# Causal attention, then two layers of windowed attention and gated feed-forward

A Trainium2 kernel in raw Bass, and a series of changes to it. Each change is traced through the code, then its result is given.

A first phase runs causal attention per batch, and `layers_phase` then runs two layers of rotary window attention and a gated feed-forward over 128 tiles, 8 windows for each of 16 layer-batches. Each engine issues its own software pipeline through `all_steps`: step w works on the tiles at lags -2 to 5, and integer batches are peeled around two `Fori` loops with a register index. The tensor engine does transposes and products, most of them three-pass, into shared PSUM banks such as `p_mix`, `p_wide`, `p_turn` and `p_val`. The scalar and vector engines read these banks to make high and low parts, probabilities, gates and sums, while Pool makes norms, rotary sums and residuals, and the sync engine moves rows. Explicit semaphores with one count per tile, head, group of heads, chunk or pair order every buffer between engines.

## The inputs

The reference program's inputs, by name, type and shape:

~~~text
L0_attn_x: float32 [8, 1024, 256]
L0_attn_wq: float32 [256, 64]
L0_attn_bq: float32 [64]
L0_attn_wk: float32 [256, 64]
L0_attn_bk: float32 [64]
L0_attn_wv: float32 [256, 64]
L0_attn_bv: float32 [64]
L0_attn_wo: float32 [64, 256]
L0_attn_bo: float32 [256]
L0_ffn_wqkv: float32 [2, 256, 1536]
L0_ffn_q_scale: float32 [2, 64]
L0_ffn_k_scale: float32 [2, 64]
L0_ffn_wo: float32 [2, 512, 256]
L0_ffn_ln_g: float32 [2, 256]
L0_ffn_ln_b: float32 [2, 256]
L0_ffn_w1: float32 [2, 256, 1364]
L0_ffn_b1: float32 [2, 1364]
L0_ffn_w2: float32 [2, 682, 256]
L0_ffn_b2: float32 [2, 256]
~~~

## The kernel

This version passes the check below. Parts that the changes do not touch are left out, as marked.

~~~python
from contextlib import ExitStack
import concourse.bass as bass
from concourse import mybir
ALU = mybir.AluOpType
ACT = mybir.ActivationFunctionType
AX = mybir.AxisListType
F32 = mybir.dt.float32
F32R = mybir.dt.float32r
P = 128
B = 8
S = 1024
NW = S // P
E = 256
KE = E // P
D = 64
H = 8
INNER = H * D
DEPTH = 2
HID = E * 4 * 2 // 3
HF = HID // P
HR = HID - HF * P
W1C = 2 * HF + 1
GR = 64
EPS = 1e-5
NORM_FLOOR = 1e-24
BIG = 3e38
MASK1 = 1e11
MASK2 = 1e24
O_QKV, O_WO = 0, KE * 3 * INNER
O_W1 = O_WO + (INNER // P) * E
O_W2 = O_W1 + KE * W1C * P
NWC = O_W2 + (HF + 1) * E
WCH = DEPTH * NWC // B
TABW = NW * 4 * D
ROWS = S + 1
PB1 = W1C
NPAR = E + 2 * KE + PB1
def post_norm_block(nc, x, wqk, wv, wo0, bqk, bvo, w_all, b2, par, tab_base, tab_scale, masks, cmask, eye, zrow, out):
    x_d = nc.dram_tensor("x_rows", [(DEPTH * B) * ROWS, E], F32).ap()
    mid_d = nc.dram_tensor("mid_rows", [B * ROWS, P], F32).ap()
    wh_d = nc.dram_tensor("w_high", [P, DEPTH * NWC], F32).ap()
    wl_d = nc.dram_tensor("w_low", [P, DEPTH * NWC], F32).ap()
    tab_d = nc.dram_tensor("rope_tables", [P, DEPTH * TABW], F32).ap()
# ... lines 44 to 46 left out
def need(engine, semaphore, value):
    if not isinstance(value, int) or value > 0:
        engine.wait_ge(semaphore, value)
def three_pass(pe, out, lhs, rhs, start, stop):
    (lh, ll), (rh, rl) = lhs, rhs
    pe.matmul(out, lh, rh, start=start, stop=False)
    pe.matmul(out, lh, rl, start=False, stop=False)
    return pe.matmul(out, ll, rh, start=False, stop=stop)
def attention_phase(nc, x, wqk, wv, wo0, bqk, bvo, w_all, tab_base, tab_scale, cmask, eye, zrow,
                    x_d, mid_d, wh_d, wl_d, tab_d):
    with ExitStack() as ctx:
        def sb(name, shape, dt=F32):
            return ctx.enter_context(nc.sbuf_tensor(name, shape, dt))
        def ps(name, shape):
            return ctx.enter_context(nc.psum_tensor(name, shape, F32))
        def sem(name):
            return ctx.enter_context(nc.semaphore(name))
# ... lines 64 to 116 left out
        CONSTS = 16 * (8 + DEPTH)
        def evacs(j):
            return (j + 1 + 3) // 4
        before = [sum(evacs(m) for m in range(j)) for j in range(NW + 1)]
        PER = before[NW]
# ... lines 122 to 166 left out
        def _(pool):
            pool.memset(half[:], -0.5).then_inc(s_half, 1)
            pool.wait_ge(s_half, 1)
            pool.wait_ge(consts_in, CONSTS)
            for layer in range(DEPTH):
                ins = pool.tensor_tensor(tabs[:, layer], tab[:],
                                         tsc[:, layer].unsqueeze(1).to_broadcast([P, NW, 4 * D]), ALU.mult)
            ins.then_inc(s_tab, 1)
            with pool.Fori(0, B // 2) as i:
                for par_ in range(2):
                    b = 2 * i + par_
                    pool.wait_ge(x_in[par_], 16 * i + 16)
                    pool.wait_ge(y_done, NW * b)
                    pool.tensor_tensor(x_bo[:], x_nat[:, par_],
                                       bvo_s[:, D:D + E].unsqueeze(1).to_broadcast([P, NW, E]), ALU.add)\
                        .then_inc(s_xbo, 1)
                    for j in range(NW):
                        pool.wait_ge(s_ve, NW * b + j + 1)
                        pool.tensor_tensor(rstd[:, j:j + 1], mv[:, j, 1:2], half[:], ALU.pow).then_inc(s_rstd, 1)
                        if j == 1:
                            pool.wait_ge(s_rawh, b + 1)
                            pool.wait_ge(w_out, 32 * b)
                            pool.tensor_tensor(raw_l[:], raw[:], raw_h[:].bitcast(F32), ALU.subtract)\
                                .then_inc(s_rawl, 1)
        @block.scalar
        def _(act):
            act.wait_ge(consts_in, CONSTS)
            act.activation(wqk_h[:], wqk_s[:], ACT.Copy).then_inc(s_ws, 1)
            act.activation(wv_h[:], wv_s[:], ACT.Copy).then_inc(s_ws, 1)
            with act.Fori(0, B // 2) as i:
                for par_ in range(2):
                    b = 2 * i + par_
                    for n in range(NW // 2):
                        act.wait_ge(p_xT, b * (NW // 2) + n + 1)
                        if n == 0:
                            act.wait_ge(p_v, b)
                        act.activation(xT_h[:, :, n * 256:(n + 1) * 256],
                                       turn[n % 2][:].rearrange("p (k t) -> p k t", k=KE), ACT.Copy).then_inc(h_xT, 1)
                    for n in range(2):
                        act.wait_ge(q_done, 2 * b + n + 1)
                        act.activation(kT[:, n * 512:(n + 1) * 512], score[0][D:2 * D, n * 512:(n + 1) * 512],
                                       ACT.Identity, bias=bqk_s[D:2 * D, 0:1]).then_inc(k_done, 1)
                    for j in range(NW):
                        nk = j + 1
                        act.wait_ge(s_low, NW * b + j + 1)
                        act.activation(prob[:, j % 2, 0:nk * P], prob[:, j % 2, 0:nk * P], ACT.Exp,
                                       bias=low[:, j:j + 1], scale=-1.0, accum_out=rsum[:, j:j + 1]).then_inc(s_exp, 1)
                        for n in range(evacs(j)):
                            c0, c1 = 4 * n, min(4 * n + 4, nk)
                            act.wait_ge(p_pT, PER * b + before[j] + n + 1)
                            act.activation(pT[:, j % 2, c0:c1, :],
                                           turn[(before[j] + n) % 2][:, 0:(c1 - c0) * P].rearrange("p (c t) -> p c t", t=P),
                                           ACT.Copy).then_inc(pT_done, 1)
                        if j == 0:
                            act.wait_ge(raw_in, 16 * b + 16)
                            act.wait_ge(w_out, 32 * b)
                            act.activation(raw_h[:], raw[:], ACT.Copy).then_inc(s_rawh, 1)
# ... lines 224 to 291 left out
        def _(pe):
            pe.wait_ge(consts_in, CONSTS)
            with pe.Fori(0, B // 2) as i:
                for par_ in range(2):
                    b = 2 * i + par_
                    pe.wait_ge(x_in[par_], 16 * i + 16)
                    for n in range(NW // 2):
                        if n == 0:
# ... lines 300 to 324 left out
                    pe.wait_ge(k_done, 2 * b + 2)
                    def scores(j):
                        nk = j + 1
                        if j >= 2:
                            pe.wait_ge(s_low, NW * b + j - 1)
                        for c in range(0, nk * P, 512):
                            w = min(512, nk * P - c)
                            ins = pe.matmul(score[j % 2][:, c:c + w], qT[:, j * P:(j + 1) * P], kT[:, c:c + w],
                                            start=True, stop=True)
                        ins.then_inc(p_s, 1)
                    def turn_probs(j):
                        nk = j + 1
                        pe.wait_ge(s_exp, NW * b + j + 1)
                        for n in range(evacs(j)):
                            m = before[j] + n
                            if m >= 2:
                                pe.wait_ge(pT_done, PER * b + m - 1)
                            for c in range(4 * n, min(4 * n + 4, nk)):
                                ins = pe.transpose(turn[m % 2][:, (c - 4 * n) * P:(c - 4 * n + 1) * P],
                                                   prob[:, j % 2, c * P:(c + 1) * P], ident[:])
                            ins.then_inc(p_pT, 1)
                    def values(j):
                        pe.wait_ge(pT_done, PER * b + before[j + 1])
                        if j == 0:
                            pe.wait_ge(v_done, b + 1)
                        else:
                            pe.wait_ge(z_done, NW * b + j)
                        for c in range(j + 1):
                            ins = pe.matmul(pz[:, 0:D], pT[:, j % 2, c, :], v[:, c, :], start=c == 0, stop=c == j)
                        ins.then_inc(p_z, 1)
# ... lines 355 to 358 left out
                    def project(j):
                        pe.wait_ge(zT_done, NW * b + j + 1)
                        pe.matmul(py[:, 0:E], zT[:, j % 2], wo_s[:], start=True, stop=True).then_inc(p_y, 1)
                    scores(0)
                    for j in range(NW):
# ... lines 364 to 373 left out
class Tile:
# ... lines 375 to 379 left out
    def done(self, per, more=0):
        return per * NW * self.i + per * self.off + more
    def slot(self, ring):
        return self.off % ring
    def uses(self, ring, more=0):
        return NW // ring * self.i + self.off // ring + more
    def is_number(self, n):
        return isinstance(self.i, int) and NW * self.i + self.off == n
TILES = DEPTH * B * NW
LAYER = B * NW
LAG_MAX = 5
class Step:
    def __init__(self, i, w, layer=None):
        self.i, self.w, self.layer = i, w, layer
        self.even = w % 2 == 0
    def tile(self, lag):
        off = self.w - lag
        if isinstance(self.i, int):
            g = NW * self.i + off
            return Tile(self.i, off, g // LAYER) if 0 <= g < TILES else None
        return Tile(self.i, off, self.layer)
def all_steps(engine, step, peel_last=False):
    last = DEPTH * B - (1 if peel_last else 0)
    for w in range(NW):
        step(Step(0, w))
    with engine.Fori(1, B) as i:
        for w in range(NW):
            step(Step(i, w, 0))
    for w in range(NW):
        step(Step(B, w))
    with engine.Fori(B + 1, last) as i:
        for w in range(NW):
            step(Step(i, w, 1))
    if peel_last:
        for w in range(NW):
            step(Step(last, w))
    for w in range(LAG_MAX):
        step(Step(DEPTH * B, w))
def layers_phase(nc, b2, par, masks, eye, x_d, mid_d, wh_d, wl_d, tab_d, out):
    with ExitStack() as ctx:
        def sb(name, shape, dt=F32):
            return ctx.enter_context(nc.sbuf_tensor(name, shape, dt))
        def ps(name, shape):
            return ctx.enter_context(nc.psum_tensor(name, shape, F32))
        def sem(name):
            return ctx.enter_context(nc.semaphore(name))
# ... lines 426 to 485 left out
        act_sq = [sem("act_q_squares"), sem("act_k_squares")]
        act_v, act_exp, act_pT = sem("act_v"), sem("act_exp"), sem("act_pT")
        act_gelu, act_gT = sem("act_gelu"), sem("act_gT_h")
        dve_qT, dve_kT, dve_xT, dve_oT, dve_hT = (sem(f"dve_{n}T_l") for n in ("q", "k", "x", "o", "h"))
        dve_least, dve_qr, dve_kr = sem("dve_least"), sem("dve_q_rope"), sem("dve_k_rope")
        dve_ss = [sem("dve_q_norms_sq"), sem("dve_k_norms_sq")]
        dve_rt = [sem("dve_q_clip"), sem("dve_k_clip")]
        dve_rinv, dve_o, dve_mid = sem("dve_rinv"), sem("dve_o"), sem("dve_mid")
        dve_mv, dve_hn, dve_hv = sem("dve_mean_var"), sem("dve_h_norm"), sem("dve_hT")
        dve_gt, dve_gT = sem("dve_gated"), sem("dve_gT_l")
        dve_x, dve_fmv, dve_out = sem("dve_x_new"), sem("dve_f_mean_var"), sem("dve_out")
        pool_half = sem("pool_half")
        pool_ve, pool_rstd, pool_fve, pool_frstd = (sem(f"pool_{n}") for n in ("ve", "rstd", "fve", "frstd"))
        pool_r1, pool_res = sem("pool_residual_part"), sem("pool_residual")
        pool_q, pool_ka, pool_k = (sem(f"pool_{n}") for n in ("q", "k_sum", "k"))
        pool_r = [sem("pool_q_inv_norm"), sem("pool_k_inv_norm")]
        block = ctx.enter_context(nc.Block())
        CONSTS = 16 * (3 + DEPTH)
        w_at = {"qkv": (O_QKV, O_WO), "wo": (O_WO, O_W1), "w1": (O_W1, O_W2), "w2": (O_W2, NWC)}
        def weight(name, chunks):
            a, b = w_at[name]
            return tuple(t[:, a:b].rearrange("p (k n) -> p k n", k=chunks) for t in (wh, wl))
# ... lines 508 to 511 left out
        def key_columns(t):
            own = t.slot(2)
            return slice(own * P, own * P + P) if t.first else slice(0, 2 * P)
        def pair_done(t, per, more=0):
            return per * (NW // 2) * t.i + per * (t.off // 2) + more
        @block.sync
        def _(sp):
# ... lines 519 to 526 left out
            def load_x(t):
                row = t.batch * ROWS + 1 + t.window * P
                n = t.slot(4)
                sp.dma_start(x_sb[:, n, 0:E], x_d[bass.ds(row, P), :]).then_inc(x_in[n], 16)
                sp.dma_start(x_sb[:, n, E:E + P], x_d[bass.ds(row - 1, P), P:E]).then_inc(x_in[n], 16)
            sp.dma_start(ident[:], eye).then_inc(consts_in, 16)
            load_x(Tile(0, 0, 0))
# ... lines 534 to 543 left out
            def step(st_):
                if st_.i is not None and isinstance(st_.i, int) and st_.i == B:
                    if st_.w == 0:
                        sp.wait_ge(pe_v, LAYER)
                        load_weights("qkv", 1)
                        sp.wait_ge(dve_qr, LAYER)
                        load_tables(1)
                    if st_.w == 2:
# ... lines 552 to 559 left out
                t = st_.tile(1)
# ... lines 561 to 564 left out
                t = st_.tile(3)
# ... lines 566 to 571 left out
                t = st_.tile(5)
# ... lines 573 to 576 left out
                t = st_.tile(2)
                if t:
                    sp.wait_ge(dve_mid, t.done(1, 1))
                    sp.dma_start(mid_d[bass.ds(mid_row(t), P), :], mid[:, t.slot(2), P:E])\
                        .then_inc(mid_out[t.slot(2)], 16)
                t = st_.tile(-2)
# ... lines 583 to 589 left out
                t = st_.tile(5)
# ... lines 591 to 602 left out
        def _(pool):
# ... lines 604 to 607 left out
            def step(st_):
                t = st_.tile(5)
# ... lines 610 to 615 left out
                t = st_.tile(3)
# ... lines 617 to 622 left out
                t = st_.tile(2)
                if t:
                    pool.wait_ge(dve_mid, t.done(1, 1))
                    need(pool, dve_x, t.done(1, -3))
                    n = t.slot(4)
                    if t.layer == 0:
                        pool.tensor_tensor(res[:, n], mid[:, t.slot(2)], b2_s[:, 0], ALU.add).then_inc(pool_res, 1)
                    else:
                        pool.tensor_tensor(res[:, n], mid[:, t.slot(2)], b2_s[:, 1], ALU.add).then_inc(pool_r1, 1)
                        pool.wait_ge(x1_in[t.slot(2)], 16 * t.uses(2, 1 - LAYER // 2))
                        pool.wait_ge(pool_r1, t.done(1, 1 - LAYER))
                        pool.tensor_tensor(res[:, n], res[:, n], x1[:, t.slot(2)], ALU.add).then_inc(pool_res, 1)
                t = st_.tile(0)
                if t:
                    slot = t.slot(2)
                    def inverse_norms(n):
                        heads = slice(n * H, (n + 1) * H)
                        pool.wait_ge(dve_rt[n], t.done(1, 1))
                        pool.tensor_tensor(r[:, slot, heads], rt[:, heads], half[:, heads], ALU.pow)\
                            .then_inc(pool_r[n], 1)
                    pool.wait_ge(dve_kr, t.done(1, 1))
                    pool.tensor_tensor(rope_a[:, 1], rope_a[:, 1], rope_b[:, 1], ALU.add).then_inc(pool_ka, 1)
                    inverse_norms(1)
                    pool.wait_ge(pool_r[1], t.done(1, 1))
                    pool.wait_ge(pool_ka, t.done(1, 1))
                    need(pool, pe_kT, t.done(1))
                    pool.tensor_tensor(kn[:].rearrange("p (h d) -> p h d", h=H), rope_a[:, 1],
                                       r[:, slot, H:2 * H].unsqueeze(2).to_broadcast([P, H, D]), ALU.mult)\
                        .then_inc(pool_k, 1)
                    pool.wait_ge(dve_qr, t.done(1, 1))
                    need(pool, pe_qT, t.done(1))
                    pool.tensor_tensor(qn[:].rearrange("p (h d) -> p h d", h=H), rope_a[:, 0], rope_b[:, 0], ALU.add)\
                        .then_inc(pool_q, 1)
                    inverse_norms(0)
            all_steps(pool, step)
        @block.scalar
        def _(act):
            act.wait_ge(consts_in, CONSTS)
            def step(st_):
                t, u = st_.tile(0), st_.tile(-1)
                def turned_x(u):
                    act.wait_ge(pe_xT, u.done(1, 1))
                    act.activation(xT_h[:], p_mix[:, 0:E].rearrange("p (k t) -> p k t", k=KE), ACT.Copy).then_inc(act_xT, 1)
                if t and t.is_number(0):
                    turned_x(t)
                a = st_.tile(1)
                if a:
                    act.wait_ge(pe_qT, a.done(1, 1))
                    act.activation(qT_h[:], p_turn[0][:].rearrange("p (c t) -> p c t", t=P), ACT.Copy).then_inc(act_qT, 1)
                    act.wait_ge(pe_kT, a.done(1, 1))
                    act.activation(kT_h[:, :, a.slot(2), :], p_turn[1][:].rearrange("p (c t) -> p c t", t=P), ACT.Copy)\
                        .then_inc(act_kT, 1)
                c = st_.tile(2)
                if c:
                    act.wait_ge(pe_oT, c.done(1, 1))
                    act.activation(oT_h[:], p_val[:].rearrange("p (k t) -> p k t", t=P), ACT.Copy).then_inc(act_oT, 1)
                def probabilities(first, last):
                    cols = key_columns(a)
                    for h in range(first, last):
                        act.wait_ge(dve_least, a.done(H, h + 1))
                        act.activation(prob[:, h, cols], prob[:, h, cols], ACT.Exp, bias=least[:, h:h + 1],
                                       scale=-1.0, accum_out=rsum[:, h:h + 1]).then_inc(act_exp, 1)
                def squares(n, product):
                    act.wait_ge(product, t.done(1, 1))
                    need(act, dve_ss[n], t.done(1))
                    act.activation(sq[:, n * H:(n + 1) * H], p_wide[1 - n][:].rearrange("p (h d) -> p h d", h=H),
                                   ACT.Square).then_inc(act_sq[n], 1)
                def turned_probs(group):
                    own = blocks_of(a)
                    for n in range(2):
                        act.wait_ge(pe_pT, a.done(4, 2 * group + n + 1))
                        src = p_turn[n][:].rearrange("p (h b t) -> p h b t", h=2, b=2)
                        act.activation(pT[:, group, 2 * n:2 * n + 2, own[0] if a.first else slice(0, 2), :],
                                       src[:, :, own[0] if a.first else slice(0, 2), :], ACT.Copy).then_inc(act_pT, 1)
                if a:
                    probabilities(0, 4)
                if t:
                    squares(1, pe_k)
                if a:
                    turned_probs(0)
                    probabilities(4, 6)
                if t:
                    squares(0, pe_q)
                if a:
                    probabilities(6, 8)
                    turned_probs(1)
                f = st_.tile(4)
                if st_.even and f:
                    act.wait_ge(dve_hv, pair_done(f, 1, 1))
                    act.activation(hT_h[:], hv[:], ACT.Copy).then_inc(act_hT, 1)
                if t:
                    act.wait_ge(pe_v, t.done(1, 1))
                    act.activation(v[:, t.slot(4)], p_wide[0][:], ACT.Copy).then_inc(act_v, 1)
                if u and not (st_.even and f):
                    turned_x(u)
                if st_.even and f:
                    def gate(n):
                        act.wait_ge(pe_w1, pair_done(f, HF + 1, n + 1))
                        need(act, dve_gt, pair_done(f, HF + 1, n - 1))
                        bank = p_wide[(n + 1) % 2]
                        col = 2 * KE + HF + n
                        if n < HF:
                            act.activation(gel[:, n % 2], bank[:, 2 * P:4 * P], ACT.Gelu,
                                           bias=par_s[:, f.layer, col:col + 1]).then_inc(act_gelu, 1)
                        else:
                            act.activation(gel[0:HR, n % 2], bank[GR:GR + HR, 0:2 * P], ACT.Gelu,
                                           bias=par_s[GR:GR + HR, f.layer, col:col + 1]).then_inc(act_gelu, 1)
                    def high(n):
                        rows = P if n < HF else HR
                        act.wait_ge(dve_gt, pair_done(f, HF + 1, n + 1))
                        act.activation(gT_h[0:rows, n], gt[0:rows, n % 3], ACT.Copy).then_inc(act_gT, 1)
                    gate(0)
                    for n in range(1, HF + 1):
                        gate(n)
                        high(n - 1)
                        if u and n == 1:
                            turned_x(u)
                    high(HF)
            all_steps(act, step, peel_last=True)
        @block.vector
        def _(dve):
            dve.wait_ge(consts_in, CONSTS)
            def step(st_):
                a, t, c, g, e = (st_.tile(n) for n in (1, 0, 2, 3, 5))
                u, f = st_.tile(-1), st_.tile(4)
                def turned_x(u):
                    dve.wait_ge(act_xT, u.done(1, 1))
                    dve.tensor_tensor(xT_l[:], p_mix[:, 0:E].rearrange("p (k t) -> p k t", k=KE),
                                      xT_h[:].bitcast(F32), ALU.subtract).then_inc(dve_xT, 1)
                if t and t.is_number(0):
                    turned_x(t)
                if a:
                    dve.wait_ge(act_qT, a.done(1, 1))
                    dve.tensor_tensor(qT_l[:], p_turn[0][:].rearrange("p (c t) -> p c t", t=P),
                                      qT_h[:].bitcast(F32), ALU.subtract).then_inc(dve_qT, 1)
                    dve.wait_ge(act_kT, a.done(1, 1))
                    dve.tensor_tensor(kT_l[:, :, a.slot(2), :], p_turn[1][:].rearrange("p (c t) -> p c t", t=P),
# ... lines 760 to 776 left out
                if g:
                    n = g.slot(2)
                    dve.wait_ge(shifted_in[n], 16 * g.uses(2, 1))
                    dve.bn_stats(st[:, n, 0], mid[:, n, 0:P])
                    dve.bn_stats(st[:, n, 1], shifted[:, n])
# ... lines 782 to 786 left out
                if final:
                    dve.bn_aggr(fmv[:, e.slot(2)], fst[:, e.slot(2)]).then_inc(dve_fmv, 1)
                def least_of(group):
                    cols = key_columns(a)
                    dve.wait_ge(pe_s, a.done(2, group + 1))
                    if group == 0:
                        dve.wait_ge(pool_r[0], a.done(1, 1))
                    at = 2 * a.slot(2) + group
                    dve.memset(took[:, at:at + 1], 0.0)
                    for h in range(4 * group, 4 * group + 4):
                        c0 = h % 4 // 2 * 2 * P
                        dve.tensor_tensor_reduce(prob[:, h, cols], p_score[h % 2][:, c0 + cols.start:c0 + cols.stop],
                                                 mask[:, a.slot(2), cols], r[:, a.slot(2), h:h + 1], BIG,
                                                 ALU.add, ALU.min, least[:, h:h + 1]).then_inc(dve_least, 1)
                def rotary(n, raised, last):
                    dve.wait_ge(act_sq[n], t.done(1, 1))
                    need(dve, last, t.done(1))
                    if n == 1 and (t.is_number(0) or t.is_number(LAYER)):
                        dve.wait_ge(tab_in, 16 * (t.layer + 1))
                    bank = p_wide[1 - n]
                    src = bank[:].rearrange("p (h s d) -> p h s d", h=H, s=2)
                    table = tab[:, t.window].rearrange("p c (s d) -> p c s d", s=2)
                    dve.tensor_tensor(rope_a[:, n], bank[:].rearrange("p (h d) -> p h d", h=H),
                                      tab[:, t.window, 2 * n].unsqueeze(1).to_broadcast([P, H, D]), ALU.mult)
                    dst = rope_b[:, n].rearrange("p h (s d) -> p h s d", s=2)
                    for s in range(2):
                        ins = dve.tensor_tensor(dst[:, :, s], src[:, :, 1 - s],
                                                table[:, 2 * n + 1, s].unsqueeze(1).to_broadcast([P, H, D // 2]),
                                                ALU.mult)
                    ins.then_inc(raised, 1)
                def squared_norms(n):
                    need(dve, pool_r[n], t.done(1))
                    dve.tensor_reduce(ss[:, n * H:(n + 1) * H], sq[:, n * H:(n + 1) * H], AX.X, ALU.add)\
                        .then_inc(dve_ss[n], 1)
                    dve.wait_ge(dve_ss[n], t.done(1, 1))
                    dve.tensor_scalar(rt[:, n * H:(n + 1) * H], ss[:, n * H:(n + 1) * H], NORM_FLOOR, None, ALU.max)\
                        .then_inc(dve_rt[n], 1)
                def values(group):
                    if group == 0:
                        dve.wait_ge(act_exp, a.done(H, H))
                        dve.reciprocal(rinv[:], rsum[:]).then_inc(dve_rinv, 1)
                        dve.wait_ge(dve_rinv, a.done(1, 1))
                        need(dve, pe_oT, a.done(1))
                    dve.wait_ge(pe_pv, a.done(2, group + 1))
                    dve.tensor_tensor(o[:, group * 256:(group + 1) * 256].rearrange("p (h d) -> p h d", h=4),
                                      p_val[:, 0:256].rearrange("p (h d) -> p h d", h=4),
                                      rinv[:, 4 * group:4 * group + 4].unsqueeze(2).to_broadcast([P, 4, D]),
                                      ALU.mult).then_inc(dve_o, 1)
# ... lines 835 to 852 left out
                if c:
                    n = c.slot(2)
                    dve.wait_ge(pe_wo, c.done(1, 1))
                    need(dve, mid_out[n], 16 * c.uses(2))
                    need(dve, pool_res, c.done(1, -1))
                    dve.tensor_tensor(mid[:, n], p_mix[:, 0:E], x_sb[:, c.slot(4), 0:E], ALU.add).then_inc(dve_mid, 1)
                if t:
                    rotary(1, dve_kr, pool_k)
                    squared_norms(1)
                    rotary(0, dve_qr, pool_q)
                if a:
                    values(0)
                if t:
                    squared_norms(0)
                if st_.even and f:
                    dve.wait_ge(pe_hT, pair_done(f, 1, 1))
                    for k in range(KE):
                        ins = dve.tensor_scalar(hv[:, k], p_mix[:, k * 2 * P:(k + 1) * 2 * P],
                                                par_s[:, f.layer, k:k + 1], par_s[:, f.layer, KE + k:KE + k + 1],
                                                ALU.mult, ALU.add)
                    ins.then_inc(dve_hv, 1)
                    dve.wait_ge(act_hT, pair_done(f, 1, 1))
                    dve.tensor_tensor(hT_l[:], hv[:], hT_h[:].bitcast(F32), ALU.subtract).then_inc(dve_hT, 1)
                elif u:
                    turned_x(u)
                if a:
                    values(1)
                if st_.even and f:
                    def gated(n):
                        rows = P if n < HF else HR
                        col = 2 * KE + (n if n < HF else 2 * HF)
                        dve.wait_ge(act_gelu, pair_done(f, HF + 1, n + 1))
                        need(dve, act_gT, pair_done(f, HF + 1, n - 2))
                        need(dve, dve_gT, pair_done(f, HF + 1, n - 2))
                        dve.scalar_tensor_tensor(gt[0:rows, n % 3], p_wide[(n + 1) % 2][0:rows, 0:2 * P],
                                                 par_s[0:rows, f.layer, col:col + 1], gel[0:rows, n % 2],
                                                 ALU.add, ALU.mult).then_inc(dve_gt, 1)
                    def low(n):
                        rows = P if n < HF else HR
                        dve.wait_ge(act_gT, pair_done(f, HF + 1, n + 1))
                        dve.tensor_tensor(gT_l[0:rows, n], gt[0:rows, n % 3], gT_h[0:rows, n].bitcast(F32),
                                          ALU.subtract).then_inc(dve_gT, 1)
                    gated(0)
                    for n in range(1, HF + 1):
                        gated(n)
                        low(n - 1)
                        if u and n == 1:
                            turned_x(u)
                    low(HF)
            all_steps(dve, step, peel_last=True)
        @block.tensor
        def _(pe):
            pe.wait_ge(consts_in, CONSTS)
            def step(st_):
                a, t, c, e = (st_.tile(n) for n in (1, 0, 2, 5))
                f = st_.tile(4) if st_.even else None
                u = st_.tile(-1)
                last_mid, last_pair = st_.tile(3), st_.tile(5)
                def mixed_bank_free():
                    if last_mid:
                        pe.wait_ge(dve_mid, last_mid.done(1, 1))
                    elif st_.tile(6):
                        pe.wait_ge(dve_x, st_.tile(6).done(1, 1))
                    if not st_.even and last_pair:
                        pe.wait_ge(dve_hv, pair_done(last_pair, 1, 1))
                def arrived(name, tile):
                    if tile.is_number(0) or tile.is_number(LAYER):
                        pe.wait_ge(w_in[name], 32 * (tile.layer + 1))
                def turn_qk():
                    need(pe, act_pT, a.done(4))
                    for n, (src, ready, raised) in enumerate(((qn, pool_q, pe_qT), (kn, pool_k, pe_kT))):
                        pe.wait_ge(ready, a.done(1, 1))
                        for m in range(H // 2):
                            ins = pe.transpose(p_turn[n][:, m * P:(m + 1) * P], src[:, m * P:(m + 1) * P], ident[:])
                        ins.then_inc(raised, 1)
                def scores(group):
                    if group == 0:
                        pe.wait_ge(dve_qT, a.done(1, 1))
                        pe.wait_ge(dve_kT, a.done(1, 1))
                        need(pe, dve_least, a.done(H))
                    else:
                        pe.wait_ge(dve_least, a.done(H, 4))
                    cols = key_columns(a)
                    for h in range(4 * group, 4 * group + 4):
                        rows, m, c0 = slice(h % 2 * D, (h % 2 + 1) * D), h // 2, h % 4 // 2 * 2 * P
                        kh, kl = (x_[rows, m].rearrange("p b t -> p (b t)")[:, cols] for x_ in (kT_h, kT_l))
                        ins = three_pass(pe, p_score[h % 2][:, c0 + cols.start:c0 + cols.stop],
                                         (qT_h[rows, m], qT_l[rows, m]), (kh, kl), True, True)
                    ins.then_inc(pe_s, 1)
                def turn_probs(group):
                    for n in range(2):
                        pe.wait_ge(act_exp, a.done(H, 4 * group + 2 * n + 2))
                        if group == 1:
                            pe.wait_ge(act_pT, a.done(4, n + 1))
                        for hh in range(2):
                            h = 4 * group + 2 * n + hh
                            for b in blocks_of(a):
                                ins = pe.transpose(p_turn[n][:, (2 * hh + b) * P:(2 * hh + b + 1) * P],
                                                   prob[:, h, b * P:(b + 1) * P], ident[:])
                        ins.then_inc(pe_pT, 1)
                def values(group):
                    if group == 0:
                        pe.wait_ge(act_v, a.done(1, 1))
                        if c:
                            pe.wait_ge(dve_oT, c.done(1, 1))
                    else:
                        pe.wait_ge(dve_o, a.done(2, 1))
                    pe.wait_ge(act_pT, a.done(4, 2 * group + 2))
                    blocks = blocks_of(a)
                    for hh in range(4):
                        h = 4 * group + hh
                        for b in blocks:
                            slot = a.slot(4) if b == a.slot(2) else (a.off - 1) % 4
                            ins = pe.matmul(p_val[:, hh * D:(hh + 1) * D], pT[:, group, hh, b],
                                            v[:, slot, h * D:(h + 1) * D], start=b == blocks[0], stop=b == blocks[-1])
                    ins.then_inc(pe_pv, 1)
                def project(n, bank, raised):
                    for k in range(KE):
                        cols = slice(n * INNER, (n + 1) * INNER)
                        ins = three_pass(pe, bank[:], (xT_h[:, k], xT_l[:, k]), (wqkv[0][:, k, cols], wqkv[1][:, k, cols]),
                                         k == 0, k == KE - 1)
                    ins.then_inc(raised, 1)
                def turn_x(u):
                    n = u.slot(4)
                    pe.wait_ge(x_in[n], 32 * u.uses(4, 1))
                    for k in range(KE):
                        ins = pe.transpose(p_mix[:, k * P:(k + 1) * P], x_sb[:, n, k * E:k * E + P], ident[:])
                    ins.then_inc(pe_xT, 1)
                if t and t.is_number(0):
                    turn_x(t)
                if a:
                    turn_qk()
                if c:
                    pe.wait_ge(dve_o, c.done(2, 2))
                    for m in range(INNER // P):
                        ins = pe.transpose(p_val[:, m * P:(m + 1) * P], o[:, m * P:(m + 1) * P], ident[:])
                    ins.then_inc(pe_oT, 1)
                if e:
                    if t:
                        pe.wait_ge(dve_xT, t.done(1, 1))
                    else:
                        mixed_bank_free()
                    arrived("w2", e)
                    pair = Tile(e.i, e.off - e.slot(2), e.layer)
                    pe.wait_ge(dve_gT, pair_done(pair, HF + 1, HF))
                    c0 = e.slot(2) * P
                    for n in range(HF + 1):
                        rows = P if n < HF else HR
                        if n == HF:
                            pe.wait_ge(dve_gT, pair_done(pair, HF + 1, HF + 1))
                        ins = three_pass(pe, p_mix[:, 0:E], (gT_h[0:rows, n, c0:c0 + P], gT_l[0:rows, n, c0:c0 + P]),
                                         (w2[0][0:rows, n], w2[1][0:rows, n]), n == 0, n == HF)
                    ins.then_inc(pe_w2, 1)
                if a:
                    scores(0)
                if t:
                    if not e:
                        pe.wait_ge(dve_xT, t.done(1, 1))
                    need(pe, act_v, t.done(1))
                    if not st_.even and last_pair:
                        pe.wait_ge(dve_gt, pair_done(last_pair, HF + 1, HF + 1))
                    arrived("qkv", t)
                    project(1, p_wide[0], pe_k)
                if c:
                    if e:
                        pe.wait_ge(dve_x, e.done(1, 1))
                    pe.wait_ge(dve_oT, c.done(1, 1))
                    arrived("wo", c)
                    for m in range(INNER // P):
                        ins = three_pass(pe, p_mix[:, 0:E], (oT_h[:, m], oT_l[:, m]), (wo[0][:, m], wo[1][:, m]),
                                         m == 0, m == INNER // P - 1)
                    ins.then_inc(pe_wo, 1)
                if a:
                    scores(1)
                    turn_probs(0)
                if t:
                    need(pe, dve_qr, t.done(1))
                    project(0, p_wide[1], pe_q)
                if f:
                    if c:
                        pe.wait_ge(dve_mid, c.done(1, 1))
                    elif e:
                        pe.wait_ge(dve_x, e.done(1, 1))
                    pe.wait_ge(dve_hn, f.done(1, 2))
                    for k in range(KE):
                        for m in range(2):
                            ins = pe.transpose(p_mix[:, (2 * k + m) * P:(2 * k + m + 1) * P],
                                               hn[:, m, k * P:(k + 1) * P], ident[:])
                    ins.then_inc(pe_hT, 1)
                if a:
                    values(0)
                    turn_probs(1)
                if t:
                    pe.wait_ge(dve_kr, t.done(1, 1))
                    project(2, p_wide[0], pe_v)
                if u and not f:
                    if c:
                        pe.wait_ge(dve_mid, c.done(1, 1))
                    elif t:
                        pe.wait_ge(dve_xT, t.done(1, 1))
                    turn_x(u)
                if a:
                    values(1)
                if f:
                    pe.wait_ge(dve_hT, pair_done(f, 1, 1))
                    arrived("w1", f)
                    for n in range(HF + 1):
                        if n == 0 and t:
                            pe.wait_ge(dve_qr, t.done(1, 1))
                        elif n == 1 and t:
                            pe.wait_ge(act_v, t.done(1, 1))
                        elif n >= 2:
                            pe.wait_ge(dve_gt, pair_done(f, HF + 1, n - 1))
                        bank = p_wide[(n + 1) % 2]
                        parts = [(n, 0, P), (HF + n, 2 * P, P)] if n < HF else [(2 * HF, 0, GR + HR)]
                        for chunk, at, width in parts:
                            for k in range(KE):
                                cols = slice(chunk * P, chunk * P + width)
                                ins = three_pass(pe, bank[0:width, at:at + 2 * P],
                                                 (w1[0][:, k, cols], w1[1][:, k, cols]), (hT_h[:, k], hT_l[:, k]),
                                                 k == 0, k == KE - 1)
                        ins.then_inc(pe_w1, 1)
                        if u and n == 1:
                            pe.wait_ge(dve_hv, pair_done(f, 1, 1))
                            turn_x(u)
            all_steps(pe, step, peel_last=True)
def kernel(**inputs):
    import numpy as np
    import concourse.bacc as bacc
    from concourse.bass_utils import run_bass_kernel_spmd
    a = {n.removeprefix("L0_"): np.asarray(v) for n, v in inputs.items()}
    def chunks(w, width=None):
        rows = -(-w.shape[0] // P) * P
        full = np.zeros((rows, w.shape[1]), w.dtype)
# ... lines 1087 to 1107 left out
    angle = np.tile((pos[:, None] * inv_freq[None, :]).astype(f), (1, 2)).astype(np.float64)
    base = ((half_idx + f(0.4 * D)) / f(1.4 * D)).astype(f).astype(np.float64)
    power = ((pos - S // 2) / f(P // 2)).astype(np.float64)
    decay = np.tile(base[None, :] ** power[:, None], (1, 2))
# ... lines 1112 to 1139 left out
    t = {n[3:]: nc.dram_tensor(n, v.shape, F32, kind="ExternalInput").ap() for n, v in arrays.items()}
    out = nc.dram_tensor("out_rows", (B * S, E), F32, kind="ExternalOutput").ap()
# ... lines 1142 to 1145 left out
~~~

## The check

Each version is built for the chip and then run in the instruction-level simulator with its race detector on. The run must end, and the outputs must be finite and agree with the reference within bounds. A version can fail by a data race (a PSUM bank conflict among them), a semaphore race, a deadlock, NaN or inf, wrong values, a read of memory that it has not written, or a refusal by the build. The simulator fills memory that was never written with NaN and refuses most reads of bytes that still belong to an earlier tile.

## Change 1, to the kernel above

~~~diff
--- before.py
+++ after.py
@@ -489,7 +489,6 @@
         dve_qT, dve_kT, dve_xT, dve_oT, dve_hT = (sem(f"dve_{n}T_l") for n in ("q", "k", "x", "o", "h"))
         dve_least, dve_qr, dve_kr = sem("dve_least"), sem("dve_q_rope"), sem("dve_k_rope")
         dve_ss = [sem("dve_q_norms_sq"), sem("dve_k_norms_sq")]
-        dve_rt = [sem("dve_q_clip"), sem("dve_k_clip")]
         dve_rinv, dve_o, dve_mid = sem("dve_rinv"), sem("dve_o"), sem("dve_mid")
         dve_mv, dve_hn, dve_hv = sem("dve_mean_var"), sem("dve_h_norm"), sem("dve_hT")
         dve_gt, dve_gT = sem("dve_gated"), sem("dve_gT_l")
@@ -498,6 +497,7 @@
         pool_ve, pool_rstd, pool_fve, pool_frstd = (sem(f"pool_{n}") for n in ("ve", "rstd", "fve", "frstd"))
         pool_r1, pool_res = sem("pool_residual_part"), sem("pool_residual")
         pool_q, pool_ka, pool_k = (sem(f"pool_{n}") for n in ("q", "k_sum", "k"))
+        pool_rt = [sem("pool_q_clip"), sem("pool_k_clip")]
         pool_r = [sem("pool_q_inv_norm"), sem("pool_k_inv_norm")]
         block = ctx.enter_context(nc.Block())
         CONSTS = 16 * (3 + DEPTH)
@@ -637,10 +637,11 @@
                     slot = t.slot(2)
                     def inverse_norms(n):
                         heads = slice(n * H, (n + 1) * H)
-                        pool.wait_ge(dve_rt[n], t.done(1, 1))
+                        pool.tensor_scalar(rt[:, heads], ss[:, heads], NORM_FLOOR, None, ALU.max).then_inc(pool_rt[n], 1)
+                        pool.wait_ge(pool_rt[n], t.done(1, 1))
                         pool.tensor_tensor(r[:, slot, heads], rt[:, heads], half[:, heads], ALU.pow)\
                             .then_inc(pool_r[n], 1)
-                    pool.wait_ge(dve_kr, t.done(1, 1))
+                    pool.wait_ge(dve_ss[1], t.done(1, 1))
                     pool.tensor_tensor(rope_a[:, 1], rope_a[:, 1], rope_b[:, 1], ALU.add).then_inc(pool_ka, 1)
                     inverse_norms(1)
                     pool.wait_ge(pool_r[1], t.done(1, 1))
@@ -649,7 +650,7 @@
                     pool.tensor_tensor(kn[:].rearrange("p (h d) -> p h d", h=H), rope_a[:, 1],
                                        r[:, slot, H:2 * H].unsqueeze(2).to_broadcast([P, H, D]), ALU.mult)\
                         .then_inc(pool_k, 1)
-                    pool.wait_ge(dve_qr, t.done(1, 1))
+                    pool.wait_ge(dve_ss[0], t.done(1, 1))
                     need(pool, pe_qT, t.done(1))
                     pool.tensor_tensor(qn[:].rearrange("p (h d) -> p h d", h=H), rope_a[:, 0], rope_b[:, 0], ALU.add)\
                         .then_inc(pool_q, 1)
@@ -676,9 +677,9 @@
                 if c:
                     act.wait_ge(pe_oT, c.done(1, 1))
                     act.activation(oT_h[:], p_val[:].rearrange("p (k t) -> p k t", t=P), ACT.Copy).then_inc(act_oT, 1)
-                def probabilities(first, last):
+                def probabilities(group):
                     cols = key_columns(a)
-                    for h in range(first, last):
+                    for h in range(4 * group, 4 * group + 4):
                         act.wait_ge(dve_least, a.done(H, h + 1))
                         act.activation(prob[:, h, cols], prob[:, h, cols], ACT.Exp, bias=least[:, h:h + 1],
                                        scale=-1.0, accum_out=rsum[:, h:h + 1]).then_inc(act_exp, 1)
@@ -695,16 +696,15 @@
                         act.activation(pT[:, group, 2 * n:2 * n + 2, own[0] if a.first else slice(0, 2), :],
                                        src[:, :, own[0] if a.first else slice(0, 2), :], ACT.Copy).then_inc(act_pT, 1)
                 if a:
-                    probabilities(0, 4)
+                    probabilities(0)
                 if t:
                     squares(1, pe_k)
                 if a:
+                    probabilities(1)
                     turned_probs(0)
-                    probabilities(4, 6)
                 if t:
                     squares(0, pe_q)
                 if a:
-                    probabilities(6, 8)
                     turned_probs(1)
                 f = st_.tile(4)
                 if st_.even and f:
@@ -814,13 +814,9 @@
                                                 table[:, 2 * n + 1, s].unsqueeze(1).to_broadcast([P, H, D // 2]),
                                                 ALU.mult)
                     ins.then_inc(raised, 1)
-                def squared_norms(n):
                     need(dve, pool_r[n], t.done(1))
                     dve.tensor_reduce(ss[:, n * H:(n + 1) * H], sq[:, n * H:(n + 1) * H], AX.X, ALU.add)\
                         .then_inc(dve_ss[n], 1)
-                    dve.wait_ge(dve_ss[n], t.done(1, 1))
-                    dve.tensor_scalar(rt[:, n * H:(n + 1) * H], ss[:, n * H:(n + 1) * H], NORM_FLOOR, None, ALU.max)\
-                        .then_inc(dve_rt[n], 1)
                 def values(group):
                     if group == 0:
                         dve.wait_ge(act_exp, a.done(H, H))
@@ -858,12 +854,9 @@
                     dve.tensor_tensor(mid[:, n], p_mix[:, 0:E], x_sb[:, c.slot(4), 0:E], ALU.add).then_inc(dve_mid, 1)
                 if t:
                     rotary(1, dve_kr, pool_k)
-                    squared_norms(1)
                     rotary(0, dve_qr, pool_q)
                 if a:
                     values(0)
-                if t:
-                    squared_norms(0)
                 if st_.even and f:
                     dve.wait_ge(pe_hT, pair_done(f, 1, 1))
                     for k in range(KE):
@@ -994,12 +987,10 @@
                         mixed_bank_free()
                     arrived("w2", e)
                     pair = Tile(e.i, e.off - e.slot(2), e.layer)
-                    pe.wait_ge(dve_gT, pair_done(pair, HF + 1, HF))
+                    pe.wait_ge(dve_gT, pair_done(pair, HF + 1, HF + 1))
                     c0 = e.slot(2) * P
                     for n in range(HF + 1):
                         rows = P if n < HF else HR
-                        if n == HF:
-                            pe.wait_ge(dve_gT, pair_done(pair, HF + 1, HF + 1))
                         ins = three_pass(pe, p_mix[:, 0:E], (gT_h[0:rows, n, c0:c0 + P], gT_l[0:rows, n, c0:c0 + P]),
                                          (w2[0][0:rows, n], w2[1][0:rows, n]), n == 0, n == HF)
                     ins.then_inc(pe_w2, 1)
~~~

This change moves the norm clip from the vector engine to Pool, folds the `ss` reduction into `rotary`, makes Pool wait on `dve_ss`, reorders `probabilities` and `turned_probs`, and merges the `dve_gT` waits. Two things are to be checked: whether `dve_ss[n]` at the awaited count implies that `rope_a` and `rope_b` are written, and whether `probabilities(1)` ahead of `turned_probs(0)` leaves no circular wait.

In `rotary` the vector engine now issues the `rope_a[:, n]` product, two `rope_b` products and then the `tensor_reduce` into `ss`, which carries `.then_inc(dve_ss[n], 1)`. The Trainium skill's PSUM page states that VectorE's queue is strict FIFO and that an attached increment fires on completion. For tile g, count g + 1 of `dve_ss[n]` therefore stands behind all four, so Pool's waits cover `rope_a`, `rope_b` and `ss`. Pool waits for `pool_rt[n]` between clip and `pow`, and `need(dve, pool_r[n], t.done(1))` keeps the next reduction off `ss` until that `pow` is done.

`probabilities(1)` needs `dve_least` counts 5 to 8 of `a`. One `least_of(1)` call raises them, and it stands above `rotary(0, ...)`, since the kernel before this change already had counts 5 and 6 ahead of `squares(0, pe_q)`. It needs `pe_s` from `scores(1)`, which waits only for count 4. On the tensor engine `scores(1)` precedes `turn_probs(0)`, whose `act_exp` counts 2 and 4 come from `probabilities(0)`. Neither asks for this tile's `act_pT`; `turn_probs(1)` asks later, after `turned_probs(0)` can run. The merged `dve_gT` wait asks for six counts that `low` raises in an earlier step, from `w1` products already issued. No circle forms.

Verdict: it passes the check.

Result: the version passed the check.

## Change 2, to the kernel above

~~~diff
--- before.py
+++ after.py
@@ -1027,6 +1027,7 @@
                     turn_probs(0)
                 if t:
                     need(pe, dve_qr, t.done(1))
+                    need(pe, act_sq[0], t.done(1))
                     project(0, p_wide[1], pe_q)
                 if f:
                     if c:
@@ -1044,6 +1045,7 @@
                     turn_probs(1)
                 if t:
                     pe.wait_ge(dve_kr, t.done(1, 1))
+                    pe.wait_ge(act_sq[1], t.done(1, 1))
                     project(2, p_wide[0], pe_v)
                 if u and not f:
                     if c:
@@ -1059,6 +1061,7 @@
                     for n in range(HF + 1):
                         if n == 0 and t:
                             pe.wait_ge(dve_qr, t.done(1, 1))
+                            pe.wait_ge(act_sq[0], t.done(1, 1))
                         elif n == 1 and t:
                             pe.wait_ge(act_v, t.done(1, 1))
                         elif n >= 2:
~~~

This change adds three tensor-engine waits on `act_sq` before `p_wide[1]` and `p_wide[0]` are overwritten by `project` and by the first `w1` product. Two things are to be checked: whether the scalar engine reaches `squares(1, pe_k)` without needing `project(2, p_wide[0], pe_v)`, and whether it raises `act_sq[0]` for `t` without needing any `w1` product that now waits for it.

The wait added before `project(2, p_wide[0], pe_v)` follows `pe.wait_ge(dve_kr, t.done(1, 1))`. The vector engine raises `dve_kr` in `rotary(1, dve_kr, pool_k)`, which begins with `dve.wait_ge(act_sq[n], t.done(1, 1))`. So count g + 1 of `dve_kr` for tile g exists only after count g + 1 of `act_sq[1]`, and the new wait is already met when reached. The scalar engine gets to `squares(1, pe_k)` through `pe_qT`, `pe_kT`, `pe_oT`, four `dve_least` counts and `pe_k`, whose products all stand ahead of `project(2, ...)` on the tensor engine.

The wait at `n == 0` follows `pe.wait_ge(dve_qr, t.done(1, 1))`, and `rotary(0, dve_qr, pool_q)` waits for `act_sq[0]` at that same count. On the scalar engine `squares(0, pe_q)` precedes `gate(0)`, the first line that awaits `pe_w1`, so no `w1` product is needed for it. The third wait, before `project(0, ...)`, asks for count g right after `need(pe, dve_qr, t.done(1))`, which implies it in the same way; at tile 0 `need` skips both. None of the three can hold the tensor engine longer.

Verdict: it passes the check.

Result: the version passed the check.

## Change 3, on top of change 1

~~~diff
--- before.py
+++ after.py
@@ -660,12 +660,10 @@
         def _(act):
             act.wait_ge(consts_in, CONSTS)
             def step(st_):
-                t, u = st_.tile(0), st_.tile(-1)
-                def turned_x(u):
-                    act.wait_ge(pe_xT, u.done(1, 1))
+                t = st_.tile(0)
+                if t:
+                    act.wait_ge(pe_xT, t.done(1, 1))
                     act.activation(xT_h[:], p_mix[:, 0:E].rearrange("p (k t) -> p k t", k=KE), ACT.Copy).then_inc(act_xT, 1)
-                if t and t.is_number(0):
-                    turned_x(t)
                 a = st_.tile(1)
                 if a:
                     act.wait_ge(pe_qT, a.done(1, 1))
@@ -713,8 +711,6 @@
                 if t:
                     act.wait_ge(pe_v, t.done(1, 1))
                     act.activation(v[:, t.slot(4)], p_wide[0][:], ACT.Copy).then_inc(act_v, 1)
-                if u and not (st_.even and f):
-                    turned_x(u)
                 if st_.even and f:
                     def gate(n):
                         act.wait_ge(pe_w1, pair_done(f, HF + 1, n + 1))
@@ -735,22 +731,17 @@
                     for n in range(1, HF + 1):
                         gate(n)
                         high(n - 1)
-                        if u and n == 1:
-                            turned_x(u)
                     high(HF)
-            all_steps(act, step, peel_last=True)
+            all_steps(act, step)
         @block.vector
         def _(dve):
             dve.wait_ge(consts_in, CONSTS)
             def step(st_):
                 a, t, c, g, e = (st_.tile(n) for n in (1, 0, 2, 3, 5))
-                u, f = st_.tile(-1), st_.tile(4)
-                def turned_x(u):
-                    dve.wait_ge(act_xT, u.done(1, 1))
+                if t:
+                    dve.wait_ge(act_xT, t.done(1, 1))
                     dve.tensor_tensor(xT_l[:], p_mix[:, 0:E].rearrange("p (k t) -> p k t", k=KE),
                                       xT_h[:].bitcast(F32), ALU.subtract).then_inc(dve_xT, 1)
-                if t and t.is_number(0):
-                    turned_x(t)
                 if a:
                     dve.wait_ge(act_qT, a.done(1, 1))
                     dve.tensor_tensor(qT_l[:], p_turn[0][:].rearrange("p (c t) -> p c t", t=P),
@@ -857,6 +848,7 @@
                     rotary(0, dve_qr, pool_q)
                 if a:
                     values(0)
+                f = st_.tile(4)
                 if st_.even and f:
                     dve.wait_ge(pe_hT, pair_done(f, 1, 1))
                     for k in range(KE):
@@ -866,8 +858,6 @@
                     ins.then_inc(dve_hv, 1)
                     dve.wait_ge(act_hT, pair_done(f, 1, 1))
                     dve.tensor_tensor(hT_l[:], hv[:], hT_h[:].bitcast(F32), ALU.subtract).then_inc(dve_hT, 1)
-                elif u:
-                    turned_x(u)
                 if a:
                     values(1)
                 if st_.even and f:
@@ -889,17 +879,14 @@
                     for n in range(1, HF + 1):
                         gated(n)
                         low(n - 1)
-                        if u and n == 1:
-                            turned_x(u)
                     low(HF)
-            all_steps(dve, step, peel_last=True)
+            all_steps(dve, step)
         @block.tensor
         def _(pe):
             pe.wait_ge(consts_in, CONSTS)
             def step(st_):
                 a, t, c, e = (st_.tile(n) for n in (1, 0, 2, 5))
                 f = st_.tile(4) if st_.even else None
-                u = st_.tile(-1)
                 last_mid, last_pair = st_.tile(3), st_.tile(5)
                 def mixed_bank_free():
                     if last_mid:
@@ -965,14 +952,13 @@
                         ins = three_pass(pe, bank[:], (xT_h[:, k], xT_l[:, k]), (wqkv[0][:, k, cols], wqkv[1][:, k, cols]),
                                          k == 0, k == KE - 1)
                     ins.then_inc(raised, 1)
-                def turn_x(u):
-                    n = u.slot(4)
-                    pe.wait_ge(x_in[n], 32 * u.uses(4, 1))
+                if t:
+                    mixed_bank_free()
+                    n = t.slot(4)
+                    pe.wait_ge(x_in[n], 32 * t.uses(4, 1))
                     for k in range(KE):
                         ins = pe.transpose(p_mix[:, k * P:(k + 1) * P], x_sb[:, n, k * E:k * E + P], ident[:])
                     ins.then_inc(pe_xT, 1)
-                if t and t.is_number(0):
-                    turn_x(t)
                 if a:
                     turn_qk()
                 if c:
@@ -1004,6 +990,8 @@
                         pe.wait_ge(dve_gt, pair_done(last_pair, HF + 1, HF + 1))
                     arrived("qkv", t)
                     project(1, p_wide[0], pe_k)
+                if a:
+                    scores(1)
                 if c:
                     if e:
                         pe.wait_ge(dve_x, e.done(1, 1))
@@ -1014,11 +1002,13 @@
                                          m == 0, m == INNER // P - 1)
                     ins.then_inc(pe_wo, 1)
                 if a:
-                    scores(1)
                     turn_probs(0)
                 if t:
                     need(pe, dve_qr, t.done(1))
                     project(0, p_wide[1], pe_q)
+                if a:
+                    values(0)
+                    turn_probs(1)
                 if f:
                     if c:
                         pe.wait_ge(dve_mid, c.done(1, 1))
@@ -1030,18 +1020,9 @@
                             ins = pe.transpose(p_mix[:, (2 * k + m) * P:(2 * k + m + 1) * P],
                                                hn[:, m, k * P:(k + 1) * P], ident[:])
                     ins.then_inc(pe_hT, 1)
-                if a:
-                    values(0)
-                    turn_probs(1)
                 if t:
                     pe.wait_ge(dve_kr, t.done(1, 1))
                     project(2, p_wide[0], pe_v)
-                if u and not f:
-                    if c:
-                        pe.wait_ge(dve_mid, c.done(1, 1))
-                    elif t:
-                        pe.wait_ge(dve_xT, t.done(1, 1))
-                    turn_x(u)
                 if a:
                     values(1)
                 if f:
@@ -1063,10 +1044,7 @@
                                                  (w1[0][:, k, cols], w1[1][:, k, cols]), (hT_h[:, k], hT_l[:, k]),
                                                  k == 0, k == KE - 1)
                         ins.then_inc(pe_w1, 1)
-                        if u and n == 1:
-                            pe.wait_ge(dve_hv, pair_done(f, 1, 1))
-                            turn_x(u)
-            all_steps(pe, step, peel_last=True)
+            all_steps(pe, step)
 def kernel(**inputs):
     import numpy as np
     import concourse.bacc as bacc
~~~

This change transposes each window of x at the start of its own step, drops the peeled last batch on three engines, and issues `scores(1)`, `values(0)` and `turn_probs(1)` earlier. Two things are to be checked: whether `mixed_bank_free` covers every outstanding reader of `p_mix` before the transposes write it, and whether the new tensor-engine order leaves no circular wait with the scalar and vector engines.

`p_mix` takes four results in turn. The x transposes are read by both copies, and PE awaits `dve_xT`, itself behind `act_xT`, before `w2` or `project(1, ...)`. PE awaits `dve_x` of `e` before `wo` writes. The `wo` sum is read by the `mid` addition, and `mixed_bank_free` awaits `dve_mid` of `tile(3)`, the previous step's `c`. The `hT` blocks are read into `hv`, and at an odd step it awaits `dve_hv` of `tile(5)`, the previous step's `f`. At the head of steps 0 to 2 no `wo` or `hT` has run yet.

The first `act_xT` and `dve_xT` need only the transposes at the head of the step. `scores(1)` needs four `dve_least` counts. `rotary(1, ...)`, directly under the `mid` addition, waits for `act_sq[1]`, which follows `probabilities(0)`; the four counts are thus raised above the `pe_wo` wait. `values(0)` and `turn_probs(1)` need `act_v`, `dve_oT`, `act_pT` and `act_exp`, while the `dve_hv` wait on the scalar engine follows `turned_probs(1)`, so none needs `pe_hT`. Without lag -1 the register loop names no tile past 127.

Verdict: it passes the check.

Result: the version passed the check.

## Change 4, on top of change 1

~~~diff
--- before.py
+++ after.py
@@ -713,8 +713,6 @@
                 if t:
                     act.wait_ge(pe_v, t.done(1, 1))
                     act.activation(v[:, t.slot(4)], p_wide[0][:], ACT.Copy).then_inc(act_v, 1)
-                if u and not (st_.even and f):
-                    turned_x(u)
                 if st_.even and f:
                     def gate(n):
                         act.wait_ge(pe_w1, pair_done(f, HF + 1, n + 1))
~~~

This change removes the scalar engine's `turned_x(u)` call for steps that are not both even and carrying a tile `f`, leaving the call for tile 0 and the one inside the gate loop. Two things are to be checked: whether `act_xT` reaches every count that the vector engine's `turned_x` awaits, and whether `xT_h` holds the window of `t` whenever `project` reads it.

At `Step(0, 0)` the scalar engine calls `turned_x(t)` for tile 0, so `act_xT` is 1. There `u` is tile 1 and `f` is None, since `tile(4)` has g = -4. The removed lines were the call for this case. The remaining one, in the gate loop, needs an even step with `f`, first met at `Step(0, 4)`. The vector engine still takes `elif u:` at `Step(0, 0)`, and `turned_x(u)` waits for `act_xT` 2.

`project` for tile 1 awaits `dve_xT` 2, which that blocked call would raise, so no stale `xT_h` is read; the fault is a stop.

At `Step(0, 1)` the scalar engine makes `qT_h` and `kT_h` of tile 0 and then waits in `probabilities(0)` for the first `dve_least`. `least_of` raises it only after `pe_s`. The tensor engine's `scores(0)` must first see `dve_qT` 1, a line of the vector engine's `Step(0, 1)`, behind the blocked `turned_x`. So the vector engine waits for the scalar engine, that for `dve_least`, and it for the vector engine again. `Step(0, 4)` is never reached.

Verdict: it deadlocks.

Result: the version deadlocked.

~~~text
DeadlockException: Deadlock detected!
simulate(): machine quiescent with 19 timeline(s) still parked — deadlock:
  core 0 I-10464: parked on SemWait { wait: SyncWait { sync_type: semaphore, id: 187, ant_name: Some("dve_qT_l"), wait_mode: sem_ge_imm, wait_value: Some(1), wait_reg: None }, receive_overhead_ns: 12 }
  core 0 I-1865: parked on SemWait { wait: SyncWait { sync_type: semaphore, id: 199, ant_name: Some("dve_mid"), wait_mode: sem_ge_imm, wait_value: Some(1), wait_reg: None }, receive_overhead_ns: 0 }
  core 0 I-3073: parked on SemWait { wait: SyncWait { sync_type: semaphore, id: 196, ant_name: Some("dve_k_norms_sq"), wait_mode: sem_ge_imm, wait_value: Some(2), wait_reg: None }, receive_overhead_ns: 35 }
[cut]
~~~

## Change 5, to the kernel above

~~~diff
--- before.py
+++ after.py
@@ -998,8 +998,6 @@
                     c0 = e.slot(2) * P
                     for n in range(HF + 1):
                         rows = P if n < HF else HR
-                        if n == HF:
-                            pe.wait_ge(dve_gT, pair_done(pair, HF + 1, HF + 1))
                         ins = three_pass(pe, p_mix[:, 0:E], (gT_h[0:rows, n, c0:c0 + P], gT_l[0:rows, n, c0:c0 + P]),
                                          (w2[0][0:rows, n], w2[1][0:rows, n]), n == 0, n == HF)
                     ins.then_inc(pe_w2, 1)
@@ -1013,6 +1011,8 @@
                         pe.wait_ge(dve_gt, pair_done(last_pair, HF + 1, HF + 1))
                     arrived("qkv", t)
                     project(1, p_wide[0], pe_k)
+                if a:
+                    scores(1)
                 if c:
                     if e:
                         pe.wait_ge(dve_x, e.done(1, 1))
@@ -1023,7 +1023,6 @@
                                          m == 0, m == INNER // P - 1)
                     ins.then_inc(pe_wo, 1)
                 if a:
-                    scores(1)
                     turn_probs(0)
                 if t:
                     need(pe, dve_qr, t.done(1))
~~~

This change removes the tensor engine's wait for the last `dve_gT` count before the final `w2` chunk and moves `scores(1)` ahead of the `wo` product. Two things are to be checked: whether some remaining wait orders `low(HF)` before the read of `gT_l[0:rows, HF]`, and whether the vector engine raises the `dve_least` count that `scores(1)` awaits without first needing `pe_wo`.

Before the `w2` product there remains `pe.wait_ge(dve_gT, pair_done(pair, HF + 1, HF))`. With `HF` = 5 it asks for five of the pair's six counts, `low(0)` to `low(4)`. `low(4)` awaits `act_gT` count 5, so the scalar engine is ordered only through `high(4)`. `high(5)` writes `gT_h[0:42, 5]` and `low(5)` writes `gT_l[0:42, 5]`, both later. At the odd step after the pair, PE's other waits ahead of the product do not help: `dve_o` comes from `values(1)`, above `gated(0)`, and `dve_xT` from `turned_x(u)` at `n == 1`.

At `n == HF`, `three_pass` first multiplies by `lh`, which is `gT_h[0:rows, n, c0:c0 + P]`. That read has no order against the copy in `high(HF)`: a data race. The read of `gT_l` in the third product lacks its order against `low(HF)` too, and is met after it.

`scores(1)` stands behind this product. Its four `dve_least` counts precede the `pe_wo` wait, because `rotary(1, ...)`, directly under the `mid` addition, needs `act_sq[1]`, raised after `probabilities(0, 4)`. The move closes no circle.

Verdict: it fails with a data race.

Result: the version failed with a data race.

~~~text
RaceCondition: Single-core race (core 0)
READ(gT_h) without proper synchronization with prior op WRITE(gT_h) which is Activation instruction #311, but this READ is only synchronized with Activation instructions through #310.
Prior Instruction I-4115 : ACT Activation wait:S[dve_gated]>=6 out=[dt.float32r@gT_h_set+1280:[[1536, 42], [1, 256]]] in=[dt.float32@gated_set+512:[[768, 42], [1, 256]], 0, 1, 0] func=ActivationFunctionType.Copy  update:S[act_gT_h]++1
Current Instruction I-11177 :  PE Matmult out=[dt.float32@p_mixed_set:[[512, 128], [1, 256]]] in=[dt.float32r@w_h_set+8192:[[8448, 42], [1, 256]], dt.float32r@gT_h_set+1280:[[1536, 42], [1, 128]]] start_tensor_calc=False stop_tensor_calc=False tile_size=(64, 128) tile_position=(0, 0) 
~~~
